# Separate input and output tiles for the residual stream so that its DMAs overlap the FFN phases, with small reorderings in the attention pair loop

A Trainium2 kernel in raw Bass, reviewed for correctness before it was run.

## The reference

~~~python
import numpy as np
import jax
import jax.numpy as jnp
def _softmax(x, axis=-1):
    return jax.nn.softmax(x, axis=axis)
def _gelu(x):
    return jax.nn.gelu(x, approximate=True)
def _silu(x):
    return jax.nn.silu(x)
def _sigmoid(x):
    return jax.nn.sigmoid(x)
def _layernorm(x, axis=-1, eps=1e-05):
    m = jnp.mean(x, axis=axis, keepdims=True)
    v = jnp.var(x, axis=axis, keepdims=True)
    return (x - m) / jnp.sqrt(v + eps)
def _scatter_add(tgt, idx, src, axis=0):
    return tgt.at[idx].add(src)
def _segment_sum(src, seg, n):
    return jax.ops.segment_sum(src, seg, n)
kernel_name = 'mk_macaron_d1_jaxref_r8_a5039a'
def setup_inputs(seed: int=0):
    np.random.seed(seed)
    _w = jnp.asarray
    def _L0_attn_setup():
        import jax, jax.numpy as jnp
        import numpy as np
        EPS = 1e-06
        def rmsnorm(x, w):
            return x * jax.lax.rsqrt(jnp.mean(x * x, axis=-1, keepdims=True) + EPS) * w
        def rope(x, freqs):
            xr = x.reshape(x.shape[:-1] + (-1, 2))
            c, s = (jnp.cos(freqs), jnp.sin(freqs))
            x0, x1 = (xr[..., 0], xr[..., 1])
            return jnp.stack([x0 * c - x1 * s, x0 * s + x1 * c], axis=-1).reshape(x.shape)
        B_, L, D = (2, 256, 256)
        Din, H, P, N = (512, 64, 64, 128)
        key = jax.random.key(seed)
        ks = jax.random.split(key, 10)
        sd = lambda fan: 1.0 / np.sqrt(fan)
        f32 = jnp.float32
        return {'x': jax.random.normal(ks[0], (B_, L, D), f32), 'Wx': (jax.random.normal(ks[1], (Din, D)) * sd(D)).astype(f32), 'Wz': (jax.random.normal(ks[2], (Din, D)) * sd(D)).astype(f32), 'WB': (jax.random.normal(ks[3], (H * N, D)) * sd(D)).astype(f32), 'WC': (jax.random.normal(ks[4], (H * N, D)) * sd(D)).astype(f32), 'Wdt': jax.random.uniform(ks[5], (H, D), f32, -0.0001, 0.0001), 'Wlam': (jax.random.normal(ks[6], (H, D)) * sd(D)).astype(f32), 'Wth': (jax.random.normal(ks[7], (H * (N // 2), D)) * sd(D)).astype(f32), 'A_log': jnp.log(jnp.linspace(1.0, N, H)).astype(f32), 'Bn_w': jnp.ones((N,), f32), 'Cn_w': jnp.ones((N,), f32), 'B_bias': jnp.ones((H, N), f32), 'C_bias': jnp.ones((H, N), f32), 'Wout': (jax.random.normal(ks[8], (D, Din)) * sd(Din)).astype(f32)}
    _L0_attn_in = _L0_attn_setup()
    def _L0_ffn_setup():
        import jax, jax.numpy as jnp
        import numpy as np
        TOP_K = 8
        key = jax.random.key(seed)
        ks = jax.random.split(key, 5)
        B, S, H, I, E = (1, 256, 256, 96, 64)
        scale = 0.02
        return {'hidden_states': jax.random.normal(ks[0], (B, S, H), jnp.float32), 'Wr': jax.random.normal(ks[1], (E, H), jnp.float32) * scale, 'Wg': jax.random.normal(ks[2], (E, H, I), jnp.float32) * scale, 'Wu': jax.random.normal(ks[3], (E, H, I), jnp.float32) * scale, 'Wd': jax.random.normal(ks[4], (E, I, H), jnp.float32) * scale}
    _L0_ffn_in = _L0_ffn_setup()
    _d = {'L0_attn_x': _L0_attn_in['x'], 'L0_attn_Wx': _L0_attn_in['Wx'], 'L0_attn_Wz': _L0_attn_in['Wz'], 'L0_attn_WB': _L0_attn_in['WB'], 'L0_attn_WC': _L0_attn_in['WC'], 'L0_attn_Wdt': _L0_attn_in['Wdt'], 'L0_attn_Wlam': _L0_attn_in['Wlam'], 'L0_attn_Wth': _L0_attn_in['Wth'], 'L0_attn_A_log': _L0_attn_in['A_log'], 'L0_attn_Bn_w': _L0_attn_in['Bn_w'], 'L0_attn_Cn_w': _L0_attn_in['Cn_w'], 'L0_attn_B_bias': _L0_attn_in['B_bias'], 'L0_attn_C_bias': _L0_attn_in['C_bias'], 'L0_attn_Wout': _L0_attn_in['Wout'], 'L0_ffn_Wr': _L0_ffn_in['Wr'], 'L0_ffn_Wg': _L0_ffn_in['Wg'], 'L0_ffn_Wu': _L0_ffn_in['Wu'], 'L0_ffn_Wd': _L0_ffn_in['Wd']}
    _x0 = _d['L0_attn_x']
    _d['L0_attn_x'] = jax.random.normal(jax.random.fold_in(jax.random.key(seed), 1), (4, 512, 256), dtype=_x0.dtype)
    del _x0
    return _d
def reference(L0_attn_x, L0_attn_Wx, L0_attn_Wz, L0_attn_WB, L0_attn_WC, L0_attn_Wdt, L0_attn_Wlam, L0_attn_Wth, L0_attn_A_log, L0_attn_Bn_w, L0_attn_Cn_w, L0_attn_B_bias, L0_attn_C_bias, L0_attn_Wout, L0_ffn_Wr, L0_ffn_Wg, L0_ffn_Wu, L0_ffn_Wd):
    def _L0_attn_ref(x, Wx, Wz, WB, WC, Wdt, Wlam, Wth, A_log, Bn_w, Cn_w, B_bias, C_bias, Wout):
        import jax, jax.numpy as jnp
        import numpy as np
        EPS = 1e-06
        def rmsnorm(x, w):
            return x * jax.lax.rsqrt(jnp.mean(x * x, axis=-1, keepdims=True) + EPS) * w
        def rope(x, freqs):
            xr = x.reshape(x.shape[:-1] + (-1, 2))
            c, s = (jnp.cos(freqs), jnp.sin(freqs))
            x0, x1 = (xr[..., 0], xr[..., 1])
            return jnp.stack([x0 * c - x1 * s, x0 * s + x1 * c], axis=-1).reshape(x.shape)
        B_, L, D = x.shape
        H = A_log.shape[0]
        N = B_bias.shape[1]
        Din = Wx.shape[0]
        P = Din // H
        xp = x @ Wx.T
        z = x @ Wz.T
        Bm = (x @ WB.T).reshape(B_, L, H, N)
        Cm = (x @ WC.T).reshape(B_, L, H, N)
        Bm = rmsnorm(Bm, Bn_w) + B_bias
        Cm = rmsnorm(Cm, Cn_w) + C_bias
        dt = jax.nn.softplus(x @ Wdt.T)
        lam = jax.nn.sigmoid(x @ Wlam.T)
        theta = (x @ Wth.T).reshape(B_, L, H, N // 2)
        theta_cumsum = jnp.cumsum(theta * dt[..., None], axis=1)
        Bm = rope(Bm, theta_cumsum)
        Cm = rope(Cm, theta_cumsum)
        xh = xp.reshape(B_, L, H, P)
        A = -jnp.exp(A_log)
        alpha = jnp.exp(dt * A)
        beta = (1.0 - lam) * dt * alpha
        gamma = lam * dt
        def step(carry, inputs):
            h, B_prev, x_prev = carry
            Bt, Ct, xt, at, bt, gt = inputs
            h = at[..., None, None] * h + jnp.einsum('bh,bhn,bhp->bhnp', bt, B_prev, x_prev) + jnp.einsum('bh,bhn,bhp->bhnp', gt, Bt, xt)
            yt = jnp.einsum('bhn,bhnp->bhp', Ct, h)
            return ((h, Bt, xt), yt)
        h0 = jnp.zeros((B_, H, N, P), x.dtype)
        carry0 = (h0, jnp.zeros((B_, H, N), x.dtype), jnp.zeros((B_, H, P), x.dtype))
        seq = (Bm.transpose(1, 0, 2, 3), Cm.transpose(1, 0, 2, 3), xh.transpose(1, 0, 2, 3), alpha.transpose(1, 0, 2), beta.transpose(1, 0, 2), gamma.transpose(1, 0, 2))
        _, ys = jax.lax.scan(step, carry0, seq)
        y = ys.transpose(1, 0, 2, 3).reshape(B_, L, H * P)
        y = y * jax.nn.silu(z)
        return y @ Wout.T
    def _L0_ffn_ref(hidden_states, Wr, Wg, Wu, Wd):
        import jax, jax.numpy as jnp
        import numpy as np
        TOP_K = 8
        B, S, H = hidden_states.shape
        E = Wr.shape[0]
        T = B * S
        x = hidden_states.reshape(T, H)
        logits = jnp.einsum('th,eh->te', x, Wr)
        probs = jax.nn.softmax(logits.astype(jnp.float32), axis=-1)
        w, idx = jax.lax.top_k(probs, TOP_K)
        w = w / jnp.sum(w, axis=-1, keepdims=True)
        w = w.astype(x.dtype)
        combine = jnp.zeros((T, E), x.dtype).at[jnp.arange(T)[:, None], idx].add(w)
        gate = jnp.einsum('th,ehi->eti', x, Wg)
        up = jnp.einsum('th,ehi->eti', x, Wu)
        h = jax.nn.silu(gate) * up
        out = jnp.einsum('eti,eih,te->th', h, Wd, combine)
        return out.reshape(B, S, H)
    x = L0_attn_x
    x = x + 0.5 * _L0_ffn_ref(_layernorm(x, axis=-1), L0_ffn_Wr, L0_ffn_Wg, L0_ffn_Wu, L0_ffn_Wd)
    x = x + _L0_attn_ref(_layernorm(x, axis=-1), L0_attn_Wx, L0_attn_Wz, L0_attn_WB, L0_attn_WC, L0_attn_Wdt, L0_attn_Wlam, L0_attn_Wth, L0_attn_A_log, L0_attn_Bn_w, L0_attn_Cn_w, L0_attn_B_bias, L0_attn_C_bias, L0_attn_Wout)
    x = x + 0.5 * _L0_ffn_ref(_layernorm(x, axis=-1), L0_ffn_Wr, L0_ffn_Wg, L0_ffn_Wu, L0_ffn_Wd)
    return x
_drawn_inputs = setup_inputs
def setup_inputs(seed=0):
    import zlib
    import numpy as np
    out = dict(_drawn_inputs(seed))
    spreads = {'L0_attn_Bn_w': (1.0, 0.6),
     'L0_attn_Cn_w': (1.0, 0.6),
     'L0_attn_B_bias': (1.0, 0.2),
     'L0_attn_C_bias': (1.0, 0.2)}
    factors = {'L0_attn_Wdt': 64.0,
     'L0_attn_Wth': 3.48,
     'L0_ffn_Wr': 8.0,
     'L0_ffn_Wg': 8.0,
     'L0_ffn_Wu': 8.0,
     'L0_ffn_Wd': 8.0}
    for name, (base, spread) in spreads.items():
        noise = np.random.default_rng([zlib.crc32(name.encode()), seed]).standard_normal(out[name].shape)
        drawn = base * np.exp(spread * noise) if base else spread * noise
        out[name] = jnp.asarray(drawn.astype(out[name].dtype))
    for name, factor in factors.items():
        out[name] = (out[name] * factor).astype(out[name].dtype)
    return out
~~~

## The kernel before

This version passed the check below.

Parts that the change does not touch are left out, as marked.

~~~python
from contextlib import ExitStack
import numpy as np
import concourse.bass as bass
from concourse import mybir
F32 = mybir.dt.float32
F32R = mybir.dt.float32r
ALU = mybir.AluOpType
ACT = mybir.ActivationFunctionType
AX_X = mybir.AxisListType.X
P = 128
BATCH, SEQ, D = 4, 512, 256
KD = D // P
NE, NI, TOPK = 64, 96, 8
GE = 4
GT = GE * NI // P
NG = NE // GE
GW = 3 * GT * D
PIECE = GW // GT
NT = NG * GT
TT = SEQ // P
LAG = 2
NH, HP, NS = 64, 8, 128
NP = NH // 2
CL = 64
NC = SEQ // CL
DIN = NH * HP
KI = DIN // P
UN = 4
PW = 2 * HP
ROWW = 2 * SEQ + NC
BCW, THW = 4 * KD * P, KD * P
EPS_LN, EPS_NORM = 1e-5, 1e-6
MAGIC = 12582912.0
TWO_PI = 6.283185
class Event:
    unit = 1
    def __init__(self, all_events, ctx, nc, name, ahead=0):
        self.sem, self.ahead = ctx.enter_context(nc.semaphore(name)), 1 + ahead
# ... lines 39 to 41 left out
    def wait(self, eng, count):
        if isinstance(count, int) and count + self.ahead <= 1:
            return
        eng.wait_ge(self.sem, count * self.unit + self.ahead)
    def hold(self, eng, count):
        self.wait(eng, count)
        eng.nop(nofuse=True)
# ... lines 49 to 60 left out
def build(nc, x_in, w_ffn, w_router, w_bc, w_th, w_x, w_z, w_dtl, w_dth, a_log, w_out, bias_in, norm_w_in,
          sel_ffn_in, ident_in, cst_in, out):
    with ExitStack() as ctx:
# ... lines 64 to 68 left out
        def sb_in(c):
            return lambda name, shape, dt=F32: c.enter_context(nc.sbuf_tensor(name, shape, dt))
        bank = [ctx.enter_context(nc.psum_tensor(f"bank{i}", [P, SEQ], F32)) for i in range(8)]
        sb = sb_in(ctx)
        xT = sb("xT", [P, KD, SEQ])
        xn = sb("xn", [P, KD, SEQ + 2])
        xh, xl = sb("xh", [P, KD, SEQ], F32R), sb("xl", [P, KD, SEQ], F32R)
        xc, sq = sb("xc", [P, KD, SEQ]), sb("sq", [P, KD, SEQ])
        std, rstd = sb("std", [P, TT]), sb("rstd", [P, TT])
        eps_ln, eps_nm, magic, half_pi = (sb(n, [P, 1]) for n in ("eps_ln", "eps_nm", "magic", "half_pi"))
        mean_w = sb("mean_w", [P, P])
        zero_w = sb("zero_w", [P, P], F32R)
        ident = sb("ident", [P, P])
        wr_sb = sb("wr_sb", [P, KD, NE])
        CST = {}
# ... lines 84 to 88 left out
        cst = sb("cst", [P, at_col])
        constant = lambda n: cst[:, CST[n][0]:CST[n][0] + CST[n][1]]
        row_sel = sb("row_sel", [P, P], F32R)
        one_hot = sb("one_hot", [P, P + 6], F32R)
        sel = sb("sel", [2 * GE, GT, P], F32R)
        with ExitStack() as ffn_ctx:
            sb = sb_in(ffn_ctx)
            sel_raw = sb("sel_raw", [2 * GE, GT, P])
            lmax, wsum, wrec = sb("lmax", [P, TT]), sb("wsum", [P, TT]), sb("wrec", [P, TT])
            lg, ex, rest, wsel, comb = (sb(n, [P, TT, NE]) for n in ("lg", "ex", "rest", "wsel", "comb"))
            top = sb("top", [P, TT, TOPK])
            comb_h, comb_l = sb("comb_h", [NE, SEQ], F32R), sb("comb_l", [NE, SEQ], F32R)
            comb_rows = [sb(f"comb_rows{i}", [2 * GE, SEQ], F32R) for i in range(2)]
            w_raw = [sb(f"w_raw{i}", [P, GW]) for i in range(2)]
            w_hi = [sb(f"w_hi{i}", [P, GW], F32R) for i in range(2)]
            w_lo = [sb(f"w_lo{i}", [P, GW], F32R) for i in range(2)]
            sg, h1, hf = ([sb(f"{n}{i}", [P, SEQ]) for i in range(2)] for n in ("sg", "h1_", "hf"))
            h_hi = [sb(f"h_hi{i}", [P, SEQ], F32R) for i in range(3)]
            h_lo = [sb(f"h_lo{i}", [P, SEQ], F32R) for i in range(3)]
        comb_dram = nc.dram_tensor("comb_dram", [NE, 2, SEQ], F32R, kind="Internal").ap().bitcast(F32)
        attn_ctx = ctx
        sb = sb_in(attn_ctx)
        xbc = [sb(f"xbc{i}", [P, 4, SEQ]) for i in range(4)]
        rot = [sb(f"rot{i}", [P, 4, SEQ]) for i in range(2)]
        tmp = sb("tmp", [P, 4, SEQ])
        sn, cs = ([sb(f"{n}{i}", [P, SEQ]) for i in range(2)] for n in ("sn", "cs"))
        ths, turns, nfr = (sb(n, [P, SEQ]) for n in ("ths", "turns", "nfr"))
        sqt = sb("sqt", [P, 2, SEQ])
        sqs = sb("sqs", [P, 2, SEQ])
        sq_hi, sq_lo = sb("sq_hi", [P, 2, SEQ], F32R), sb("sq_lo", [P, 2, SEQ], F32R)
        btr = sb("btr", [P, 2, SEQ])
        x1, x2 = sb("x1", [P, NH, TT, HP]), sb("x2", [P, NH, TT, HP])
        x1p = [sb(f"x1p{i}", [P, P]) for i in range(4)]
        x2p = [sb(f"x2p{i}", [P, P]) for i in range(4)]
        xwp = [sb(f"xwp{i}", [P, P]) for i in range(2)]
# ... lines 124 to 140 left out
        rc_in, rc, rc_hi, rc_lo = sb("rc_in", [P, 32]), sb("rc", [P, 32]), sb("rc_hi", [P, 32], F32R), sb("rc_lo", [P, 32], F32R)
        dks = [xc[:, i, :] for i in range(2)]
        m1, m2 = sq[:, 0, :], sq[:, 1, :]
        one, cum = sb("one", [P, 1]), sb("cum", [P, SEQ])
# ... lines 145 to 162 left out
        row_dram = nc.dram_tensor("row_dram", [NP, 4, ROWW], F32R, kind="Internal").ap().bitcast(F32)
        rr_dram = [nc.dram_tensor(f"rr_dram{i}", [2, 8, SEQ], F32R, kind="Internal").ap().bitcast(F32) for i in range(2)]
        a_const, a_x, a_out = arr("a_const"), arr("a_x"), arr("a_out")
        a_wraw = [arr(f"a_wraw{i}") for i in range(2)]
        a_combw, a_comb = arr("a_combw"), [arr(f"a_comb{i}") for i in range(2)]
        e_init, e_phase = ev("e_init"), ev("e_phase")
        e_mean, e_xc, e_sq, e_var, e_std, e_rstd, e_xn, e_xh, e_xl = (
            ev(n) for n in "e_mean e_xc e_sq e_var e_std e_rstd e_xn e_xh e_xl".split())
        e_lg, e_sub, e_ex, e_chain, e_comb, e_ct, e_ch, e_cl = (
            ev(n) for n in "e_lg e_sub e_ex e_chain e_comb e_ct e_ch e_cl".split())
        e_hz = ev("e_hz")
        e_g, e_u, e_cb, e_down = ev("e_g"), ev("e_u"), ev("e_cb", 2 * GT), ev("e_down")
        e_silu, e_h1, e_h = ev("e_silu", 2), ev("e_h1", 2), ev("e_h", 2)
        e_hh, e_hl = ev("e_hh", LAG), ev("e_hl", LAG)
        e_wA, e_wP = ev("e_wA"), ev("e_wP")
        PHASES = 3
        def end_phase(e, n):
            e_phase.mark(e.drain())
            e_phase.hold(e, 5 * (n + 1))
        def ln_pe(e, r):
            for k in range(KD):
                ins = e.matmul(bank[2][:, :], mean_w[:, :], xT[:, k, :], start=k == 0, stop=k == KD - 1)
            e_mean.mark(ins)
            e_sq.wait(e, r + 1)
            for t in range(TT):
                for k in range(KD):
                    ins = e.matmul(bank[3][:, t:t + 1], sq[:, k, t * P:(t + 1) * P], mean_w[:, 0:1], start=k == 0, stop=k == KD - 1)
            e_var.mark(ins)
            e_rstd.wait(e, r + 1)
            for t in range(TT):
                ins = e.matmul(bank[2][:, t * P:(t + 1) * P], rstd[:, t:t + 1].to_broadcast([P, P]), ident[:, :], start=True, stop=True)
            e_rb.mark(ins)
        e_rb = ev("e_rb")
        def ln_dve(e, r, between):
            e_mean.wait(e, r + 1)
            for k in range(KD):
                ins = e.tensor_tensor(xc[:, k, :], xT[:, k, :], bank[2][:, :], ALU.subtract)
            e_xc.mark(ins)
            between()
            e_std.wait(e, r + 1)
            e_rstd.mark(e.reciprocal(rstd[:, :], std[:, :]))
            e_rb.wait(e, r + 1)
            for k in range(KD):
                e_xn.mark(e.tensor_tensor(xn[:, k, 0:SEQ], xc[:, k, :], bank[2][:, :], ALU.mult))
            for k in range(KD):
                e_xh.wait(e, KD * r + k + 1)
                e_xl.mark(e.tensor_tensor(xl[:, k, :], xn[:, k, 0:SEQ], xh[:, k, :].bitcast(F32), ALU.subtract))
        def ln_act(e, r, between):
            e_xc.wait(e, r + 1)
            e_sq.mark(e.activation(sq[:, :, :], xc[:, :, :], ACT.Square))
            e_var.wait(e, r + 1)
            e_std.mark(e.activation(std[:, :], bank[3][:, 0:TT], ACT.Sqrt, bias=eps_ln[:, 0:1]))
            between()
            for k in range(KD):
                e_xn.wait(e, KD * r + k + 1)
                e_xh.mark(e.activation(xh[:, k, :], xn[:, k, 0:SEQ], ACT.Copy))
        lgb, ctb = bank[6], bank[7]
        def router_pe(e, f, r):
            e_xn.wait(e, KD * (r + 1))
# ... lines 222 to 226 left out
        def comb_pe(e, f):
            e_comb.hold(e, f + 1)
            for t in range(TT):
                ins = e.transpose(ctb[0:NE, t * P:(t + 1) * P], comb[:, t, :], ident[:, :])
            e_ct.mark(ins)
        CHAIN = 9
        def router_dve(e, f):
            n = [0]
            def step(ins):
                e_chain.mark(ins)
                n[0] += 1
                e_chain.hold(e, f * CHAIN + n[0])
            logits = lgb[:, 0:TT * NE].rearrange("p (t n) -> p t n", t=TT)
            wide = lambda a: a[:, :].unsqueeze(2).to_broadcast([P, TT, NE])
            e_lg.wait(e, f + 1)
            step(e.tensor_reduce(lmax[:, :], logits, AX_X, ALU.max))
            e_sub.mark(e.tensor_tensor(lg[:, :, :], logits, wide(lmax), ALU.subtract))
            e_ex.hold(e, f + 1)
            for t in range(TT):
                ins = e.max(top[:, t, :], ex[:, t, :])
            step(ins)
            for t in range(TT):
                step(e.match_replace(rest[:, t, :], top[:, t, :], ex[:, t, :], -1.0))
            step(e.scalar_tensor_tensor(wsel[:, :, :], rest[:, :, :], 0.0, ex[:, :, :], ALU.is_lt, ALU.mult))
            step(e.tensor_reduce(wsum[:, :], wsel[:, :, :], AX_X, ALU.add))
            step(e.reciprocal(wrec[:, :], wsum[:, :]))
            assert n[0] == CHAIN
            e_comb.mark(e.tensor_tensor(comb[:, :, :], wsel[:, :, :], wide(wrec), ALU.mult))
        def comb_dve(e, f):
            e_ch.wait(e, f + 1)
            e_cl.mark(e.tensor_tensor(comb_l[:, :], ctb[0:NE, :], comb_h[:, :].bitcast(F32), ALU.subtract))
        def router_act(e, f):
            e_sub.wait(e, f + 1)
# ... lines 260 to 263 left out
        def router_sp(e, f):
            e_ch.hold(e, f + 1)
            a_combw.mark(e.dma_start(comb_dram[:, 0, :], comb_h[:, :].bitcast(F32)))
            e_cl.hold(e, f + 1)
            a_combw.mark(e.dma_start(comb_dram[:, 1, :], comb_l[:, :].bitcast(F32)))
            a_combw.hold(e, 2 * (f + 1))
        DOWNS = NT + LAG
        SPLITS = NG * GT
        wg = lambda w, k, i: w[:, k * GT * P + i * P:k * GT * P + (i + 1) * P]
        wu = lambda w, k, i: wg(w, KD + k, i)
        wd = lambda w, i, m: w[:, 2 * KD * GT * P + i * D + m * P:2 * KD * GT * P + i * D + (m + 1) * P]
        piece = lambda w, i: w[:, i * PIECE:(i + 1) * PIECE]
# ... lines 276 to 283 left out
        def ffn_pe(e, f):
# ... lines 285 to 293 left out
            def group(g, G, it, first, last):
                def gate_up(i):
                    T = G * GT + i
# ... lines 297 to 305 left out
                for i in range(GT):
                    T = G * GT + i
# ... lines 308 to 323 left out
                    if i == 0:
                        a_comb[g].wait(e, f * (NG // 2) + it + 1)
                    e_h.wait(e, T + 1 - 2)
                    e_cb.mark(e.matmul(bank[6 + s][:, :], sel[:, i, :], comb_rows[g][:, :], start=True, stop=True))
                    if not (first and g == 0 and i < LAG):
                        e_hl.wait(e, T + 1 - LAG)
# ... lines 330 to 338 left out
        def ffn_act(e, f):
            def silu(T, s):
                e_g.wait(e, T + 1)
                e_h1.wait(e, T + 1 - 2)
                e_silu.mark(e.activation(sg[s][:, :], bank[2 + s][:, :], ACT.Silu))
            def group(g, G, it, first, last):
                for i in range(GT):
                    T = G * GT + i
                    s = (g * GT + i) % 2
                    tau = (it * 2 + g) * GT + i
                    if first and g == 0 and i < 2:
                        if i == 0:
# ... lines 351 to 360 left out
                    nx = 1 - g
                    a_wraw[nx].wait(e, f * (NG // 2) + it + 1 + g)
                    if i < 2:
                        e_u.wait(e, GT * G)
                    else:
                        e_down.wait(e, f * DOWNS + (it * 2 + g) * GT + LAG)
                    e_wA.mark(e.activation(piece(w_hi[nx], i), piece(w_raw[nx], i), ACT.Copy))
            each_group(e, f, group)
        def ffn_pool(e, f):
            def lo(s, i):
                e_wP.mark(e.tensor_tensor(piece(w_lo[s], i), piece(w_raw[s], i), piece(w_hi[s], i).bitcast(F32), ALU.subtract))
            for i in range(GT):
                e_wA.wait(e, f * SPLITS + i + 1)
                lo(0, i)
            def group(g, G, it, first, last):
                if not (last and g):
                    for i in range(GT):
                        e_wA.wait(e, GT * (G + 1) + i + 1)
                        lo(1 - g, i)
            each_group(e, f, group)
        def ffn_start_dve(e, f):
            for m in range(KD):
                for i in range(GT - LAG, GT):
                    e.memset(wd(w_hi[1], i, m).bitcast(F32), 0.0)
                    e.memset(wd(w_lo[1], i, m).bitcast(F32), 0.0)
            for sl in range(3 - LAG, 3):
                e.memset(h_hi[sl][:, :].bitcast(F32), 0.0)
                ins = e.memset(h_lo[sl][:, :].bitcast(F32), 0.0)
            e_hz.mark(ins)
        def ffn_dve(e, f):
            def group(g, G, it, first, last):
                for i in range(GT):
                    T = G * GT + i
                    s = (g * GT + i) % 2
                    e_silu.wait(e, T + 1)
                    e_u.wait(e, T + 1)
                    e_h1.mark(e.tensor_tensor(h1[s][:, :], sg[s][:, :], bank[4 + s][:, :], ALU.mult))
                    if first and g == 0 and i == 0:
                        comb_dve(e, f)
                    e_cb.wait(e, T + 1)
                    e_h1.wait(e, T + 1)
                    e_h.mark(e.tensor_tensor(hf[s][:, :], h1[s][:, :], bank[6 + s][:, :], ALU.mult))
                    e_hh.wait(e, T + 1)
                    e_hl.mark(e.tensor_tensor(h_lo[(g * GT + i) % 3][:, :], hf[s][:, :],
                                              h_hi[(g * GT + i) % 3][:, :].bitcast(F32), ALU.subtract))
            each_group(e, f, group)
            e_down.wait(e, (f + 1) * DOWNS)
            for m in range(KD):
                e.scalar_tensor_tensor(xT[:, m, :], bank[m][:, :], 0.5, xT[:, m, :], ALU.mult, ALU.add)
        def ffn_load_sp(e, f):
            for g in range(2):
                a_wraw[g].mark(e.dma_start(w_raw[g][:, :], w_ffn[g]))
        def ffn_sp(e, f):
            def group(g, G, it, first, last):
                e_cb.wait(e, GT * (G - 1))
                n = it * 2 + g
                src = comb_dram[n * GE:(n + 1) * GE] if last else comb_dram[bass.ds(n * GE, GE), :, :]
                a_comb[g].mark(e.dma_start(comb_rows[g][:, :].bitcast(F32), src.rearrange("n h t -> (n h) t")))
                if not last:
                    e_wP.wait(e, GT * (G + 1))
                    a_wraw[g].mark(e.dma_start(w_raw[g][:, :], w_ffn[bass.ds(n + 2, 1), :, :].rearrange("a p c -> (a p) c")))
            each_group(e, f, group)
        a_r1, a_r2, a_roww = arr("a_r1"), arr("a_r2"), arr("a_roww")
        a_rows, a_rr = [arr(f"a_rows{i}") for i in range(4)], [arr(f"a_rr{i}") for i in range(2)]
# ... lines 425 to 436 left out
        W = [bank[4], bank[5], bank[6], bank[7]]
        XBANK = [bank[0], bank[1]]
        SSB, YB = bank[2], bank[3]
        pair_w = lambda w, i, k: w[:, (i * KD + k) * P:(i * KD + k + 1) * P]
        xpair = [(xh[:, k, :], xl[:, k, :]) for k in range(KD)]
        y4 = lambda a: a.rearrange("p (k h d) -> p k h d", k=NC, h=2 * UN)
        xbanks = [bank[3], W[3], W[0], W[1]]
        def prep_pe(e, b):
            def inner(t):
# ... lines 446 to 466 left out
            ss_pe(e, b * NP + 1, 1)
            e_p4.hold(e, b + 1)
            for k in range(NC):
                ins = e.matmul(W[2][CL:P, k * CL:(k + 1) * CL], dect[:, k * CL:(k + 1) * CL], ident[0:NH, 0:NH],
# ... lines 471 to 507 left out
        PREP_STEPS = 10
# ... lines 509 to 693 left out
        def R_act(e, gm):
            e_ssm.wait(e, 4 * (gm + 1))
            a_r1.wait(e, gm)
            e_sr.mark(e.activation(stdr[:, :], SSB[0:8, :], ACT.Sqrt, scale=1.0 / NS, bias=eps_nm[0:8, 0:1]))
        def R_dve(e, gm):
            a_r1.wait(e, gm + 1)
            a_r2.wait(e, 2 * gm)
# ... lines 701 to 706 left out
        def R_sp(e, gm, par, cnt):
# ... lines 708 to 716 left out
            for a in range(2):
                src = rr_dram[par].rearrange("h (g a) t -> a h g t", a=2)[a]
                a_rr[par].mark(e.dma_start(rrow[32 * par + 2 * a:32 * par + 2 * a + 2, :, :].bitcast(F32), src))
        def F_pe(e, n, j, cnt):
            par = (j // 2) % 2
            if j % 2 == 0:
# ... lines 723 to 762 left out
        def F_pool(e, n, j, types):
            R = rot[j % 2]
# ... lines 765 to 778 left out
        def K1_pe(e, p, j, with_F, with_T):
            R = rot[j % 2]
# ... lines 781 to 803 left out
        def K_dve1(e, p, j):
# ... lines 805 to 808 left out
            for a in range(2):
                g, c = W[3 if a == 0 else 0][:, half], slice(a * SEQ // 2, (a + 1) * SEQ // 2)
                e.tensor_tensor(m1[:, c], g, dk[:, c], ALU.mult)
                ins = e.tensor_tensor(m2[:, c], g, constant("diag_mask")[:, c], ALU.mult)
            e_M.mark(ins)
        def K2_pe(e, p, j):
# ... lines 815 to 818 left out
            S = W[3]
# ... lines 820 to 828 left out
        def K_dve2(e, p, j):
            e_S.wait(e, p + 1)
            e_Y.wait(e, p)
            v = lambda a: a.rearrange("p (c k) -> p c k", k=NC)[:, :, 1:NC]
            e_sm.mark(e.tensor_tensor(v(st_in[:, :]), v(W[3][:, 0:256]),
                                      constant("head_mask").rearrange("p (c k) -> p c k", k=NC - 1), ALU.mult))
            e_sm.wait(e, p + 1)
            e_H.mark(e.tensor_tensor_scan(st[:, :], W[3][:, 256:512], st_in[:, :], 0.0, ALU.mult, ALU.add))
        def Y_pe(e, p, j, yev):
            if j == 0:
                e_yev.wait(e, yev)
            R, y, hist = rot[j % 2], YB[:, :].rearrange("p (k w) -> p k w", k=NC), st[:, :].rearrange("p (o w k) -> p o w k", o=2, k=NC)
            c16 = slice(PW * j, PW * j + PW)
            c4 = lambda a: a.rearrange("p (c k d) -> p c k d", k=2, d=HP)
            for a in range(2):
                for t in range(TT):
# ... lines 845 to 853 left out
        def Y_dve(e, p, q4, n):
# ... lines 855 to 857 left out
            else:
                dec, cols = decay_t[CL:P, :, bass.ds(q4, UN), :], bass.ds(q4 * PW, UN * PW)
            dec = dec.rearrange("p k q a -> p k (q a)").unsqueeze(3).to_broadcast([CL, NC, 2 * UN, HP])
            e_ym.mark(e.tensor_tensor(y4(ytmp), y4(YB[CL:P, :]), dec, ALU.mult))
            e_ym.wait(e, n + 1)
            for h in range(2):
                of = lambda a: a.rearrange("p (t h w) -> p t h w", t=TT, h=2)[:, :, h, :]
                ins = e.tensor_tensor(ysb[h * CL:(h + 1) * CL, :, cols], of(ytmp), of(YB[0:CL, :]), ALU.add)
            e_yev.mark(ins)
        e_ym = ev("e_ym")
        def turn(eng, e, b, it, first, last):
            N, Q = b * NP + it * UN, it * UN
            NB = NP // UN
            for j in range(UN):
                n, q, p = N + j, Q + j, N + j - 1
                jp = (j - 1) % UN
                T = not (last and j == UN - 1)
                A = not last or j == 0
                SS = not last or j <= 1
                RG = j % 2 == 1 and not (last and j == 3)
                K = not (first and j == 0)
                gm = b * (NP // 2) + it * 2 + j // 2
                if eng == "pe":
                    if first and j == 1:
                        e_D.wait(e, n)
                    if T:
                        a_rows[(j + 1) % 4].wait(e, b * NB + it + 1 + (j == 3))
                        T_pe(e, n + 1, j + 1)
                    F_pe(e, n, j, b * NB + it + 1)
                    if A:
                        A_pe(e, n + 3, j + 3, [0])
                    F_pe2(e, n, j, T)
                    if A:
                        A_pe(e, n + 3, j + 3, [1])
                    if SS:
                        ss_pe(e, n + 2, j)
                    if K:
                        K1_pe(e, p, jp, True, T)
                    if A:
                        A_pe(e, n + 3, j + 3, [2])
                    if K:
                        K2_pe(e, p, jp)
                    if A:
                        A_pe(e, n + 3, j + 3, [3])
                    if K:
                        Y_pe(e, p, jp, b * NB + it)
                elif eng == "act":
                    if T:
# ... lines 906 to 908 left out
                    if not (last and j >= 2):
                        st_act(e, n + 2, j, b * (NP // 2) + it * 2 + 2 + j // 2)
                    if A:
                        A_act(e, n + 3, j + 3, [0])
                    if not last:
                        sb_act(e, n + 4, j, b * (NP // 2) + it * 2 + 3 + j // 2)
                    if T:
                        T_act2(e, n + 1, j + 1)
# ... lines 917 to 947 left out
                elif eng == "dve":
                    if j == 1 and not first:
                        Y_dve(e, n - 2, q - 1 - UN, b * NB + it - 1)
                    if T:
                        T_dve1(e, n + 1, j + 1)
# ... lines 953 to 959 left out
                    if RG:
                        R_dve(e, gm + 1)
                    if K:
                        K_dve2(e, p, jp)
                    F_dve3(e, n, j, q, [1])
                elif eng == "sp":
                    if not (last and j >= 2):
                        e_S.hold(e, n - 1)
                        s = (j + 2) % 4
                        src = row_dram[q + 2] if isinstance(q, int) else row_dram[bass.ds(q + 2, 1)].rearrange("a r w -> (a r) w")
                        a_rows[s].mark(e.dma_start(rows[32 * s:32 * s + 4, :].bitcast(F32), src))
                    if not (last and j >= 1):
                        e_tP.hold(e, n + 2)
                        src = w_th[q + 3] if isinstance(q, int) else w_th[bass.ds(q + 3, 1)].rearrange("a p w -> (a p) w")
                        a_th[(j + 1) % 2].mark(e.dma_start(th_raw[(j + 1) % 2][:, :], src))
                    if not last:
                        e_bP.hold(e, n + 3)
                        src = w_bc[q + 4] if isinstance(q, int) else w_bc[bass.ds(q + 4, 1)].rearrange("a p w -> (a p) w")
                        a_wb[j % 2].mark(e.dma_start(wb_raw[j % 2][:, :], src))
                    if RG:
                        R_sp(e, gm + 1, (j // 2 + 1) % 2, b * NB + it + 1)
        def pairs(eng, e, b):
            N, NB = b * NP, NP // UN
            G = b * (NP // 2)
            if eng == "pe":
                e_p3.wait(e, 3 * b + 3)
                e_x12.wait(e, b + 1)
                a_rows[0].wait(e, b * NB + 1)
                T_pe(e, N, 0)
                e_tu.wait(e, N + 1)
# ... lines 990 to 999 left out
                st_pool(e, N, 0)
                sb_pool(e, N, 0)
                sb_pool(e, N + 1, 1)
                A_pool(e, N)
                sb_pool(e, N + 2, 0)
                sq_pool(e, N)
                A_pool(e, N + 1)
                sq_pool(e, N + 1)
                e_x12.wait(e, b + 1)
                XP_pool(e, N, 0, 0)
                st_pool(e, N + 1, 1)
                A_pool(e, N + 2)
                sb_pool(e, N + 3, 1)
                sq_pool(e, N + 2, [0])
            elif eng == "dve":
                T_dve1(e, N, 0)
                T_dve2(e, N, 0)
                R_dve(e, G)
            elif eng == "sp":
                R_sp(e, G, 0, b * NB + 1)
            turn(eng, e, b, 0, True, False)
            with e.Fori(1, NB - 1) as it:
                turn(eng, e, b, it, False, False)
            turn(eng, e, b, NB - 1, False, True)
            if eng == "sp":
                e_t.hold(e, 2 * (N + NP - 3))
                a_tw.mark(e.dma_start(wz_sb, w_z))
                a_tw.mark(e.dma_start(wo_sb, w_out))
            p, j = N + NP - 1, UN - 1
            if eng == "pe":
                K1_pe(e, p, j, False, False)
                K2_pe(e, p, j)
                Y_pe(e, p, j, 0)
            elif eng == "act":
                K_act(e, p, j)
            elif eng == "dve":
                K_dve1(e, p, j)
                K_dve2(e, p, j)
                Y_dve(e, p, NP - UN, b * NB + NB - 1)
        def tail_pe(e, b):
            a_tw.wait(e, 2 * (b + 1))
            for f in range(KI):
                for k in range(KD):
                    ins = e.matmul(bank[4 + f][:, :], wz_sb[:, k, f * P:(f + 1) * P], xn[:, k, 0:SEQ], start=k == 0, stop=k == KD - 1)
                e_z.mark(ins)
            e_yev.wait(e, (b + 1) * (NP // UN))
            for f in range(KI):
                for t in range(TT):
                    ins = e.transpose(bank[f][:, t * P:(t + 1) * P], ysb[:, t, f * P:(f + 1) * P], ident[:, :])
                e_yT.mark(ins)
            e_gt.wait(e, KI * (b + 1))
            for m in range(KD):
                for f in range(KI):
                    ins = e.matmul(bank[4 + m][:, :], wo_sb[:, f, m * P:(m + 1) * P], gated[:, f, :], start=f == 0, stop=f == KI - 1)
                e_o.mark(ins)
        def tail_act(e, b):
            e_Y.wait(e, (b + 1) * NP)
            for f in range(KI):
                e_z.wait(e, KI * b + f + 1)
                e_sz.mark(e.activation(silu_z[:, f, :], bank[4 + f][:, :], ACT.Silu))
        def tail_dve(e, b):
            for f in range(KI):
                e_sz.wait(e, KI * b + f + 1)
                e_yT.wait(e, KI * b + f + 1)
                e_gt.mark(e.tensor_tensor(gated[:, f, :], silu_z[:, f, :], bank[f][:, :], ALU.mult))
            for m in range(KD):
                e_o.wait(e, KD * b + m + 1)
                e.tensor_tensor(xT[:, m, :], xT[:, m, :], bank[4 + m][:, :], ALU.add)
        NCONST = 4
        block = ctx.enter_context(nc.Block())
        def give_ahead(e, n):
            for v in events[n::5]:
                v.give_ahead(e)
        @block.tensor
        def _(e):
            give_ahead(e, 0)
            a_const.wait(e, NCONST)
            e_init.wait(e, 3)
            with e.Fori(0, BATCH) as b:
                a_x.wait(e, b + 1)
                ln_pe(e, 3 * b)
                router_pe(e, 2 * b, 3 * b)
                e_xl.wait(e, KD * (3 * b + 1))
                ffn_pe(e, 2 * b)
                end_phase(e, PHASES * b)
                ln_pe(e, 3 * b + 1)
                e_xn.wait(e, KD * (3 * b + 2))
                prep_pe(e, b)
                pairs("pe", e, b)
                tail_pe(e, b)
                end_phase(e, PHASES * b + 1)
                ln_pe(e, 3 * b + 2)
                router_pe(e, 2 * b + 1, 3 * b + 2)
                e_xl.wait(e, KD * (3 * b + 3))
                ffn_pe(e, 2 * b + 1)
                end_phase(e, PHASES * b + 2)
        @block.scalar
        def _(e):
# ... lines 1098 to 1102 left out
            e_init.wait(e, 3)
            with e.Fori(0, BATCH) as b:
                ln_act(e, 3 * b, lambda: ffn_start_act(e, 2 * b))
                router_act(e, 2 * b)
                ffn_act(e, 2 * b)
                end_phase(e, PHASES * b)
                ln_act(e, 3 * b + 1, lambda: attn_start_act(e, b))
                prep_act(e, b)
                pairs("act", e, b)
                tail_act(e, b)
                end_phase(e, PHASES * b + 1)
                ln_act(e, 3 * b + 2, lambda: ffn_start_act(e, 2 * b + 1))
                router_act(e, 2 * b + 1)
                ffn_act(e, 2 * b + 1)
                end_phase(e, PHASES * b + 2)
        @block.gpsimd
        def _(e):
            give_ahead(e, 2)
            e.memset(zero_w[:, :].bitcast(F32), 0.0)
            e.memset(mean_w[:, :], 1.0 / D)
            e.memset(xn[:, :, SEQ:], 0.0)
            e.memset(eps_nm[:, :], EPS_NORM)
            e.memset(magic[:, :], MAGIC)
            e.memset(half_pi[:, :], float(np.pi / 2))
            e_init.mark(e.memset(eps_ln[:, :], EPS_LN))
            with e.Fori(0, BATCH) as b:
                ffn_pool(e, 2 * b)
                end_phase(e, PHASES * b)
                pairs("pool", e, b)
                end_phase(e, PHASES * b + 1)
                ffn_pool(e, 2 * b + 1)
                end_phase(e, PHASES * b + 2)
        @block.vector
        def _(e):
            give_ahead(e, 3)
            e_init.mark(e.memset(top[:, :, :], 0.0))
            with e.Fori(0, BATCH) as b:
                ln_dve(e, 3 * b, lambda: ffn_start_dve(e, 2 * b))
                router_dve(e, 2 * b)
                ffn_dve(e, 2 * b)
                end_phase(e, PHASES * b)
                ln_dve(e, 3 * b + 1, lambda: None)
                a_aw.wait(e, 6 * (b + 1))
                prep_dve(e, b)
                pairs("dve", e, b)
                tail_dve(e, b)
                end_phase(e, PHASES * b + 1)
                ln_dve(e, 3 * b + 2, lambda: ffn_start_dve(e, 2 * b + 1))
                router_dve(e, 2 * b + 1)
                ffn_dve(e, 2 * b + 1)
                end_phase(e, PHASES * b + 2)
        @block.sync
        def _(e):
            give_ahead(e, 4)
            a_const.mark(e.dma_start(sel_raw[:, :, :], sel_ffn_in))
            a_const.mark(e.dma_start(ident[:, :], ident_in))
            a_const.mark(e.dma_start(wr_sb[:, :, :], w_router))
            a_const.mark(e.dma_start(cst[:, :], cst_in))
            e_init.wait(e, 3)
            with e.Fori(0, BATCH) as b:
                a_out.wait(e, b)
                a_x.mark(e.dma_start(xT[:, :, :], x_in[bass.ds(b, 1), :, :, :].rearrange("a p k t -> (a p) k t")))
                ffn_load_sp(e, 2 * b)
                router_sp(e, 2 * b)
                ffn_sp(e, 2 * b)
                end_phase(e, PHASES * b)
                attn_load_sp(e, b)
                early_sp(e, b)
                prep_sp(e, b)
                pairs("sp", e, b)
                end_phase(e, PHASES * b + 1)
                ffn_load_sp(e, 2 * b + 1)
                router_sp(e, 2 * b + 1)
                ffn_sp(e, 2 * b + 1)
                end_phase(e, PHASES * b + 2)
                a_out.mark(e.dma_start(out[bass.ds(b, 1), :, :, :].rearrange("a p k t -> (a p) k t"), xT[:, :, :]))
            a_out.wait(e, BATCH)
def feature_major(w):
    return np.ascontiguousarray(w.reshape(-1, P, w.shape[1]).transpose(1, 0, 2))
def arrays_of(a):
    x = a["L0_attn_x"].transpose(0, 2, 1).reshape(BATCH, KD, P, SEQ).transpose(0, 2, 1, 3)
    groups = []
    for n in range(NG):
        s = slice(n * GE, (n + 1) * GE)
        g, u = (a[w][s].transpose(1, 0, 2).reshape(KD, P, GT * P).transpose(1, 0, 2).reshape(P, -1)
                for w in ("L0_ffn_Wg", "L0_ffn_Wu"))
        d = a["L0_ffn_Wd"][s].reshape(GT, P, D).transpose(1, 0, 2).reshape(P, -1)
        groups.append(np.concatenate([g, u, d], axis=1))
    def tiles(w, eo):
        w = w.reshape(NP, 2, -1, eo, D).transpose(0, 3, 4, 1, 2).reshape(NP, eo, KD, P, P)
        return w.transpose(0, 3, 1, 2, 4)
    bc = np.concatenate([tiles(a["L0_attn_WB"], 2), tiles(a["L0_attn_WC"], 2)], axis=2).reshape(NP, P, BCW)
    th = tiles(a["L0_attn_Wth"], 1).reshape(NP, P, THW)
    per_row = lambda v: v.reshape(NP, 2, NS // 2, 2).transpose(1, 2, 0, 3).reshape(P, NP, 2)
    bias = np.concatenate([per_row(a["L0_attn_B_bias"]), per_row(a["L0_attn_C_bias"])], axis=2)
    nw = np.concatenate([np.tile(a[w].reshape(NS // 2, 2), (2, 1)) for w in ("L0_attn_Bn_w", "L0_attn_Cn_w")], axis=1)
    by_parity = lambda v: v.reshape(NP, 2, -1).transpose(1, 0, 2).reshape(NH, -1)
    sel = np.zeros((2 * GE, GT, P), np.float32)
    for i in range(GT):
# ... lines 1202 to 1215 left out
    arrays = {
        "x_in": x,
        "w_ffn": np.stack(groups),
        "w_router": feature_major(a["L0_ffn_Wr"].T),
# ... lines 1220 to 1234 left out
def kernel(**inputs):
# ... lines 1236 to 1239 left out
    args = [nc.dram_tensor(n, v.shape, mybir.dt.from_np(v.dtype), kind="ExternalInput").ap() for n, v in arrays.items()]
    out = nc.dram_tensor("out_x", (BATCH, P, KD, SEQ), F32, kind="ExternalOutput").ap()
    build(nc, *args, out)
    r = run_bass_kernel_spmd(nc, [arrays], core_ids=[0])
    got = r.results[0]["out_x"]
    return np.ascontiguousarray(got.transpose(0, 3, 2, 1).reshape(BATCH, SEQ, D))
~~~

## The change

The batch loop should no longer stall between trips on loading `x` and storing the result. The next batch's input is fetched into `x_first` during the second FFN, and the result goes to `x_last`, so that its store can overlap the next trip. `xT` holds the residual only between the two FFNs. In the attention pairs, `F_pe` is issued after the first quarter of `A_pe`, and the first `R_dve` comes ahead of `T_dve1`, to shorten waits.

~~~diff
--- before.py
+++ after.py
@@ -104,8 +104,10 @@
             w_lo = [sb(f"w_lo{i}", [P, GW], F32R) for i in range(2)]
             sg, h1, hf = ([sb(f"{n}{i}", [P, SEQ]) for i in range(2)] for n in ("sg", "h1_", "hf"))
             h_hi = [sb(f"h_hi{i}", [P, SEQ], F32R) for i in range(3)]
             h_lo = [sb(f"h_lo{i}", [P, SEQ], F32R) for i in range(3)]
+            x_first = sb("x_first", [P, KD, SEQ])
+            x_last = sb("x_last", [P, KD, SEQ])
         comb_dram = nc.dram_tensor("comb_dram", [NE, 2, SEQ], F32R, kind="Internal").ap().bitcast(F32)
         attn_ctx = ctx
         sb = sb_in(attn_ctx)
         xbc = [sb(f"xbc{i}", [P, 4, SEQ]) for i in range(4)]
@@ -178,11 +180,11 @@
         PHASES = 3
         def end_phase(e, n):
             e_phase.mark(e.drain())
             e_phase.hold(e, 5 * (n + 1))
-        def ln_pe(e, r):
+        def ln_pe(e, r, x=xT):
             for k in range(KD):
-                ins = e.matmul(bank[2][:, :], mean_w[:, :], xT[:, k, :], start=k == 0, stop=k == KD - 1)
+                ins = e.matmul(bank[2][:, :], mean_w[:, :], x[:, k, :], start=k == 0, stop=k == KD - 1)
             e_mean.mark(ins)
             e_sq.wait(e, r + 1)
             for t in range(TT):
                 for k in range(KD):
@@ -192,12 +194,12 @@
             for t in range(TT):
                 ins = e.matmul(bank[2][:, t * P:(t + 1) * P], rstd[:, t:t + 1].to_broadcast([P, P]), ident[:, :], start=True, stop=True)
             e_rb.mark(ins)
         e_rb = ev("e_rb")
-        def ln_dve(e, r, between):
+        def ln_dve(e, r, between, x=xT):
             e_mean.wait(e, r + 1)
             for k in range(KD):
-                ins = e.tensor_tensor(xc[:, k, :], xT[:, k, :], bank[2][:, :], ALU.subtract)
+                ins = e.tensor_tensor(xc[:, k, :], x[:, k, :], bank[2][:, :], ALU.subtract)
             e_xc.mark(ins)
             between()
             e_std.wait(e, r + 1)
             e_rstd.mark(e.reciprocal(rstd[:, :], std[:, :]))
@@ -386,9 +388,9 @@
             for sl in range(3 - LAG, 3):
                 e.memset(h_hi[sl][:, :].bitcast(F32), 0.0)
                 ins = e.memset(h_lo[sl][:, :].bitcast(F32), 0.0)
             e_hz.mark(ins)
-        def ffn_dve(e, f):
+        def ffn_dve(e, f, x_from, x_to):
             def group(g, G, it, first, last):
                 for i in range(GT):
                     T = G * GT + i
                     s = (g * GT + i) % 2
@@ -405,9 +407,9 @@
                                               h_hi[(g * GT + i) % 3][:, :].bitcast(F32), ALU.subtract))
             each_group(e, f, group)
             e_down.wait(e, (f + 1) * DOWNS)
             for m in range(KD):
-                e.scalar_tensor_tensor(xT[:, m, :], bank[m][:, :], 0.5, xT[:, m, :], ALU.mult, ALU.add)
+                e.scalar_tensor_tensor(x_to[:, m, :], bank[m][:, :], 0.5, x_from[:, m, :], ALU.mult, ALU.add)
         def ffn_load_sp(e, f):
             for g in range(2):
                 a_wraw[g].mark(e.dma_start(w_raw[g][:, :], w_ffn[g]))
         def ffn_sp(e, f):
@@ -882,11 +884,11 @@
                         e_D.wait(e, n)
                     if T:
                         a_rows[(j + 1) % 4].wait(e, b * NB + it + 1 + (j == 3))
                         T_pe(e, n + 1, j + 1)
-                    F_pe(e, n, j, b * NB + it + 1)
                     if A:
                         A_pe(e, n + 3, j + 3, [0])
+                    F_pe(e, n, j, b * NB + it + 1)
                     F_pe2(e, n, j, T)
                     if A:
                         A_pe(e, n + 3, j + 3, [1])
                     if SS:
@@ -1011,11 +1013,11 @@
                 A_pool(e, N + 2)
                 sb_pool(e, N + 3, 1)
                 sq_pool(e, N + 2, [0])
             elif eng == "dve":
+                R_dve(e, G)
                 T_dve1(e, N, 0)
                 T_dve2(e, N, 0)
-                R_dve(e, G)
             elif eng == "sp":
                 R_sp(e, G, 0, b * NB + 1)
             turn(eng, e, b, 0, True, False)
             with e.Fori(1, NB - 1) as it:
@@ -1076,9 +1078,9 @@
             a_const.wait(e, NCONST)
             e_init.wait(e, 3)
             with e.Fori(0, BATCH) as b:
                 a_x.wait(e, b + 1)
-                ln_pe(e, 3 * b)
+                ln_pe(e, 3 * b, x_first)
                 router_pe(e, 2 * b, 3 * b)
                 e_xl.wait(e, KD * (3 * b + 1))
                 ffn_pe(e, 2 * b)
                 end_phase(e, PHASES * b)
@@ -1136,11 +1138,11 @@
         def _(e):
             give_ahead(e, 3)
             e_init.mark(e.memset(top[:, :, :], 0.0))
             with e.Fori(0, BATCH) as b:
-                ln_dve(e, 3 * b, lambda: ffn_start_dve(e, 2 * b))
+                ln_dve(e, 3 * b, lambda: ffn_start_dve(e, 2 * b), x_first)
                 router_dve(e, 2 * b)
-                ffn_dve(e, 2 * b)
+                ffn_dve(e, 2 * b, x_first, xT)
                 end_phase(e, PHASES * b)
                 ln_dve(e, 3 * b + 1, lambda: None)
                 a_aw.wait(e, 6 * (b + 1))
                 prep_dve(e, b)
@@ -1148,9 +1150,9 @@
                 tail_dve(e, b)
                 end_phase(e, PHASES * b + 1)
                 ln_dve(e, 3 * b + 2, lambda: ffn_start_dve(e, 2 * b + 1))
                 router_dve(e, 2 * b + 1)
-                ffn_dve(e, 2 * b + 1)
+                ffn_dve(e, 2 * b + 1, xT, x_last)
                 end_phase(e, PHASES * b + 2)
         @block.sync
         def _(e):
             give_ahead(e, 4)
@@ -1164,19 +1166,22 @@
                 a_x.mark(e.dma_start(xT[:, :, :], x_in[bass.ds(b, 1), :, :, :].rearrange("a p k t -> (a p) k t")))
                 ffn_load_sp(e, 2 * b)
                 router_sp(e, 2 * b)
                 ffn_sp(e, 2 * b)
+                a_out.hold(e, b)
                 end_phase(e, PHASES * b)
                 attn_load_sp(e, b)
                 early_sp(e, b)
                 prep_sp(e, b)
                 pairs("sp", e, b)
                 end_phase(e, PHASES * b + 1)
                 ffn_load_sp(e, 2 * b + 1)
+                a_x.mark(e.dma_start(x_first[:, :, :], x_in[bass.ds((b + 1) % BATCH, 1), :, :, :].rearrange("a p k t -> (a p) k t")))
                 router_sp(e, 2 * b + 1)
                 ffn_sp(e, 2 * b + 1)
                 end_phase(e, PHASES * b + 2)
-                a_out.mark(e.dma_start(out[bass.ds(b, 1), :, :, :].rearrange("a p k t -> (a p) k t"), xT[:, :, :]))
+                a_out.mark(e.dma_start(out[bass.ds(b, 1), :, :, :].rearrange("a p k t -> (a p) k t"), x_last[:, :, :]))
+            a_x.hold(e, BATCH + 1)
             a_out.wait(e, BATCH)
 def feature_major(w):
     return np.ascontiguousarray(w.reshape(-1, P, w.shape[1]).transpose(1, 0, 2))
 def arrays_of(a):
~~~

## The check

The check is the build for the chip, then a run in the instruction-level simulator with its race detector on. The run must end, and the outputs must be finite and agree with the reference within bounds. The ways it can end:

A. it passes
B. a data race: two accesses to the same memory (SBUF, PSUM or DRAM) that nothing orders, a PSUM bank conflict among them
C. a semaphore race: a wait that different increments can meet, or an increment or clear that is not ordered with a wait and can change what the wait sees
D. deadlock or hang: instructions wait on each other for ever, whether the build finds the cycle, the simulator stops, or the run times out
E. NaN or inf turns up in an output or on the way
F. wrong values: finite, but they differ from the reference by more than the check allows
G. a read of memory that was never written or still holds another tile's data, or an access out of bounds
H. the build refuses the kernel: no space, an operand or instruction that the hardware rules do not allow, or a check of the builder such as low-precision accumulation
I. the chip stops the program with an error

## The review, before the run

**`x_first`: who writes it, who reads it.** This is the riskiest place. The readers are `ln_pe(e, 3 * b, x_first)`, `ln_dve(..., x_first)` and the end of `ffn_dve(e, 2 * b, x_first, xT)`, all in the first phase of every trip. The only writer shown is the DMA `x_first[:, :, :] <- x_in[bass.ds((b + 1) % BATCH, 1)]`, issued by SP in the third phase of trip b. It serves trip b+1.

No load of `x_in[0]` into `x_first` stands before the loop. The top of the SP loop is unchanged and still issues `a_x.mark(e.dma_start(xT[:, :, :], x_in[bass.ds(b, 1)...`.

Trip 0:
- SP loads `xT`, which brings `a_x` to one arrival.
- PE passes `a_x.wait(e, b + 1)`, a wait for 1, on that load.
- PE then issues `e.matmul(bank[2][:, :], mean_w[:, :], x[:, k, :], ...)` on `x_first`, which nothing has written.

The visible start-up memsets go to `zero_w`, `mean_w`, `xn`, `eps_*`, `magic`, `half_pi` and `top`. The start-up loads go to `sel_raw`, `ident`, `wr_sb` and `cst`. None is `x_first`. Attention buffers reuse its bytes only later. The operand is therefore the simulator's NaN fill, in the first LayerNorm matmul of the run.

**`a_x` counts.** `a_x.hold(e, BATCH + 1)` expects five arrivals: one before the loop and one per trip. The code issues two per trip, eight in all, so the hold does not hang.

In trip 1, PE waits for 2. Arrival 2 is trip 0's `x_first` load and arrival 3 is trip 1's `xT` load. SP does not wait for the former before it issues the latter. The DMA page of the Trainium skill says that two DMAs in flight on one semaphore can fill a count together before either has landed. That is a semaphore race, with an unordered read of `x_first` behind it, but one trip later.

**`xT`.** The leftover load writes it in each trip, and `ffn_dve(e, 2 * b, x_first, xT)` writes it too. In trip 0 the chain `a_x`, PE, `e_mean`, DVE orders the two. From trip 1 the PE wait no longer covers the `xT` load, so the two writes are unordered. This also comes later than the first read.

**`x_last` and `a_out`.** DVE writes `x_last` in the third phase, `end_phase` orders that before the store, and `a_out.wait(e, b)` at the top of the loop covers the store. The added `a_out.hold(e, b)` before the first `end_phase` protects `x_last` from attention buffers over the same bytes. Safe.

**Overwriting `x_first`.** Its load is issued after two `end_phase` barriers, so the readers of phase 1 and the overlapping attention buffers are finished. Safe.

**Space.** Each new tile takes 2·512·4 = 4 KiB per partition. The FFN scope grows from about 93 to 101 KiB, and the visible attention tiles already pass that. A lack of space is unlikely.

**Index.** `(b + 1) % BATCH` stays within 0..3. Modulo on a loop value appears nowhere else in the visible code, so it carries a small build risk.

**`F_pe` after `A_pe(..., [0])`.** PE's order changes, but the waits inside both functions are partly hidden. `A_pe` for pair n+3 should not need F of pair n beyond bank reuse. A cycle is possible but not indicated.

**`R_dve` before `T_dve1`.** It waits for `a_r1`, which depends on `R_act` and `R_sp`. If ACT ran T's second half before `R_act`, this would hang. The hidden lines do not settle it, and it lies after the first FFN.

**Numerics.** `scalar_tensor_tensor` still computes 0.5·bank + x with equal shapes. The arithmetic would be unchanged if `x_first` held the batch.

**Least trust.** The first-trip read of `x_first`, with the SP loop head that still feeds `xT`. The failure should be a read of never-written memory. It could be reported as NaN. If the run continues past it, the `a_x` and `xT` races of trip 1 follow.

Chances: A 2%, B 9%, C 9%, D 3%, E 27%, F 2%, G 44%, H 3%, I 1%.

Forecast: G.

## The result

The version read memory that it had not written, or went out of bounds.

~~~text
RuntimeError: Attempt to read data for sbuf tensor x_first (id: 58) accessed memory that's uninitialized
~~~

## The repair

A later version passed the same check. Against the failing version:

~~~diff
--- before.py
+++ after.py
@@ -1150,26 +1150,25 @@
                 tail_dve(e, b)
                 end_phase(e, PHASES * b + 1)
                 ln_dve(e, 3 * b + 2, lambda: ffn_start_dve(e, 2 * b + 1))
                 router_dve(e, 2 * b + 1)
                 ffn_dve(e, 2 * b + 1, xT, x_last)
                 end_phase(e, PHASES * b + 2)
         @block.sync
         def _(e):
             give_ahead(e, 4)
+            a_x.mark(e.dma_start(x_first[:, :, :], x_in[0]))
             a_const.mark(e.dma_start(sel_raw[:, :, :], sel_ffn_in))
             a_const.mark(e.dma_start(ident[:, :], ident_in))
             a_const.mark(e.dma_start(wr_sb[:, :, :], w_router))
             a_const.mark(e.dma_start(cst[:, :], cst_in))
             e_init.wait(e, 3)
             with e.Fori(0, BATCH) as b:
-                a_out.wait(e, b)
-                a_x.mark(e.dma_start(xT[:, :, :], x_in[bass.ds(b, 1), :, :, :].rearrange("a p k t -> (a p) k t")))
                 ffn_load_sp(e, 2 * b)
                 router_sp(e, 2 * b)
                 ffn_sp(e, 2 * b)
                 a_out.hold(e, b)
                 end_phase(e, PHASES * b)
                 attn_load_sp(e, b)
                 early_sp(e, b)
                 prep_sp(e, b)
                 pairs("sp", e, b)
~~~

## Which parts matter

Each of these was run through the same check:

- only the part of the repair at lines 1159 to 1159 (from `a_const.mark(e.dma_start(sel_raw[:, :, :], sel_ffn_in))`) of the failing version: passed the check
- only the part of the repair at lines 1165 to 1166 (from `a_out.wait(e, b)`) of the failing version: deadlocked ("DeadlockException: Deadlock detected! / simulate(): machine quiescent with 29 timeline(s) still parked — deadlock: /   core 0 I-3555: parked on SemWait { wait: SyncWait { sync_type: semaphore, id: 111, ant_name: Some("e_xc"), wait_mode: sem_ge_reg, wait_value: None, wait_reg: Some("Activation_tmp_3552") }, receive_overhead_ns: 8 }")

## Why

**The fault.** The change moved the first LayerNorm and the first FFN onto a new tile, but left the load for trip 0 pointing at the old one. The readers are `ln_pe(e, 3 * b, x_first)`, `ln_dve(..., x_first)` and `ffn_dve(e, 2 * b, x_first, xT)`. The only writer of `x_first` is the DMA from `x_in[bass.ds((b + 1) % BATCH, 1)...]`. SP issues it after two `end_phase` calls of trip b, and it carries the batch for trip b+1. Nothing supplies batch 0 before trip 0 reads it; the index wraps to 0 in the last trip, which is too late.

**How the message comes about, in trip 0.**
1. SP issues the unchanged `a_x.mark(e.dma_start(xT[:, :, :], x_in[bass.ds(b, 1)...`. That gives `a_x` its first arrival.
2. PE passes `a_x.wait(e, b + 1)`, a wait for one arrival. The semaphore counts a load; it does not know which tile was loaded.
3. `ln_pe` issues `e.matmul(bank[2][:, :], mean_w[:, :], x[:, k, :], ...)` with `x` equal to `x_first`.
4. The first write of `x_first` still lies two phase barriers ahead, and PE takes part in those barriers. The tool reports `x_first` as "memory that's uninitialized".

The message names no instruction. PE is the first reader by count, because DVE reads `x_first` only after `e_mean`, which PE marks after these matmuls.

**What the runs of parts decide.** The added prologue line `a_x.mark(e.dma_start(x_first[:, :, :], x_in[0]))` passes the check alone. It removes the fault, since it gives trip 0 the data that its readers need.

Removing the two lines at the loop head, alone, deadlocks. PE then stands at `a_x.wait(e, b + 1)` in trip 0, before `ln_pe`. The next increment of `a_x` is SP's `x_first` load in the third phase. SP stands earlier, in the first phase, where `router_sp` begins with `e_ch.hold(e, f + 1)`. That event belongs to the router's combine step, which needs the LayerNorm that PE has not begun. So PE waits for SP's later load, and SP waits for work behind PE's wait. DVE is stopped at `e_mean.wait`, and ACT at `e_xc.wait`, the wait that the message prints.

**What the removal is for.** It does not cure the reported fault, but it makes the counts exact.
- **Whole repair:** the prologue is arrival 1 and the load in trip b is arrival b+2. PE in trip b+1 waits for b+2, and the last `a_x.hold(e, BATCH + 1)` waits for 1 + 4 = 5, which is every load.
- **Prologue line only:** each trip adds two arrivals, nine in all. PE in trip 1 waits for 2, while the `x_first` load it needs is arrival 3. The wait can pass on the prologue and the first `xT` load.

With the prologue line only, `a_x` no longer orders the later loads before their readers.

The removed `a_out.wait(e, b)` guarded `xT` when the store read from it. The store now reads `x_last`, which the added `a_out.hold(e, b)` and the last `a_out.wait` cover.

**Not involved.** The reordered `F_pe`/`A_pe` and `R_dve`/`T_dve1`, the `% BATCH` index, the space for two tiles and `x_last` are all in the versions that passed.

**Not settled.** Nothing shown tells why the version with the prologue line only, and its loose counts, drew no race report. The class behind `arr` is left out, and how the detector orders DMAs of one queue is not shown.

## On a chip

Yes, by the code: in trip 0 the first LayerNorm and the residual add would work on whatever bytes lay in `x_first`, so batch 0 would come out wrong unless those bytes happened to be batch 0. Nothing shown says what those bytes would be, and no run on a chip is shown.

## The review in hindsight

The forecast was right. The deciding step was to search for a writer of `x_first` ahead of its first reader: "No load of `x_in[0]` into `x_first` stands before the loop." Counting `a_x` in trip 0 then showed that the `xT` load lets PE through. Reading `a_x.hold(e, BATCH + 1)` as "one before the loop and one per trip" also described the repair's count.

As a forecast of this check, one step was put too strongly. The review says of trip 1 "That is a semaphore race", calls the two writes of `xT` "unordered", and expects these races to follow. The run with the prologue line only kept the `xT` load and two arrivals per trip, and it passed. The count mismatch is real, but a report from the detector was not established. SP's later DMAs and holds on the same queue were not weighed, and part of the semaphore classes is left out.

The doubts about the modulo index and the reordered pair code are closed by the passing runs.

## What to carry to other kernels

When a load inside a loop becomes a prefetch for the next trip, look for the prologue load that serves the first trip. A wait on a shared arrival count for fewer loads than have been issued by then does not by itself show which DMA landed, and with two in flight on one semaphore such a wait can pass before either has landed whole, so name the tile behind each arrival and count arrivals against waits for the first, second and last trips. Adding the prologue and removing the old load belong together: here removal alone deadlocked, and the prologue alone passed with counts that no longer match the loads.
